# A change to a kernel

A Trainium2 kernel in raw Bass. Each change is traced through the code before it is run; then its result is given, and at the end why.

## The inputs

From the reference program:

~~~python
kernel_name = 'mk_xattn_ffn_d1_seqx_r4_fd9c96'
~~~

The reference program's inputs, by name, type and shape:

~~~text
x: float32 [4, 512, 512]
ctx_2048: float32 [4, 512, 512]
mask_BxSx4224_bf0: bool [4, 512, 1056]
L0_xattn_wq: float32 [512, 512]
L0_xattn_wk: float32 [512, 512]
L0_xattn_wv: float32 [512, 512]
L0_xattn_wo: float32 [512, 512]
L0_ffn_gate_w: float32 [64, 512]
L0_ffn_gate_up_proj: float32 [64, 512, 384]
L0_ffn_down_proj: float32 [64, 192, 512]
L0_ffn_shared_gate_w: float32 [384, 512]
L0_ffn_shared_up_w: float32 [384, 512]
L0_ffn_shared_down_w: float32 [512, 384]
~~~

## The kernel

This version passes the check below. Parts that the changes do not touch are left out, as marked.

~~~python
from contextlib import ExitStack
import numpy as np
import concourse.bass as bass
from concourse import mybir
F32 = mybir.dt.float32
F32R = mybir.dt.float32r
BF16 = mybir.dt.bfloat16
I32 = mybir.dt.int32
U32 = mybir.dt.uint32
ALU = mybir.AluOpType
ACT = mybir.ActivationFunctionType
AX = mybir.AxisListType
P = 128
B, S, D = 4, 512, 512
T = B * S
C = D // P
NT = S // P
KV = 2 * S
E, K, CAP = 64, 6, 128
I = 192
SI = 2 * I
EPS = 1e-5
SCALE = float(D) ** -0.5
ROWS = T + CAP
OVER = float(1 << 20)
BANKS = 4
FIRST = [("xnT", i) for i in range(NT)] + [("q", m) for m in range(C)] + [("k", m) for m in range(C)]
def groups_of(more):
    nxt = more * 1
    return (
        [("v", 0), ("v", 1), ("pT", 0), ("pT", 1), ("v", 2), ("pT", 2), ("pT", 3), ("v", 3)]
        + [("pT", n) for n in range(4, 2 * NT)]
        + [("xnT", 0), ("xnT", 1)] * nxt + [("av", m) for m in range(C)]
        + [("xnT", 2), ("xnT", 3)] * nxt + [("wo", i) for i in range(NT)]
        + [("q", 0), ("q", 1)] * nxt + [("x2T", i) for i in range(NT)] + [("q", 2), ("q", 3)] * nxt
        + [("logitsT", 0)] + [("k", 0)] * nxt + [("logits", 0)]
        + [("k", 1), ("k", 2), ("k", 3)] * nxt + [("pos", 0), ("pos", 1)]
    )
GROUPS = {"first": FIRST, True: groups_of(True), False: groups_of(False)}
PER = len(GROUPS[True])
assert PER % BANKS == 0 and len(FIRST) % BANKS == 0
AT = {key: {name: n for n, name in enumerate(groups)} for key, groups in GROUPS.items()}
SPLIT = {key: [g for g in groups if g[0] in ("xnT", "q", "k", "v", "pT", "av", "x2T")]
         for key, groups in GROUPS.items()}
SPLIT_AT = {key: {name: n for n, name in enumerate(groups)} for key, groups in SPLIT.items()}
FIRST_ITEMS = ["gate", "wq'", "wk'", "ctxT'", "wv'"]
ITEMS = ["ctx", "wo", "ctxT'", "wq'", "wk'", "wv'"]
WSLOT = {"wq'": 0, "wk'": 1, "wv'": 0, "wo": 1}
def place(b, key, group):
    return AT[key][group] if key == "first" else len(FIRST) + b * PER + AT[key][group]
def split_place(b, key, group):
    if key == "first":
        return SPLIT_AT[key][group]
    return len(SPLIT["first"]) + b * len(SPLIT[True]) + SPLIT_AT[key][group]
def item_place(b, key, name):
    return FIRST_ITEMS.index(name) if key == "first" else len(FIRST_ITEMS) + b * len(ITEMS) + ITEMS.index(name)
def wait_alone(eng, sem, value, passed):
    eng.wait_ge(sem, value)
    eng.sem_inc(passed, 1)
def attention_and_router(nc, ctx, t, table, x2_rows):
    def sb(name, shape, dt=F32):
        return ctx.enter_context(nc.sbuf_tensor(name, shape, dt))
    def sem(name):
        return ctx.enter_context(nc.semaphore(name))
    def pair(name, shape):
        return sb(name + "_hi", shape, F32R), sb(name + "_lo", shape, F32R)
# ... lines 67 to 84 left out
    before = sb("before", [P, P], BF16)
# ... lines 86 to 111 left out
    earlier = sb("earlier", [P, NT + 1, E], BF16)
    posk = sb("posk", [P, NT, K])
    over = sb("over", [P, NT, K])
    slotf = sb("slotf", [P, NT, K])
    slot = sb("slot", [P, NT, K], I32)
    tok = sb("tok", [P, NT])
    rows = sb("rows", [P, NT, K, 2])
    bank = ctx.enter_context(nc.psum_tensor("bank", [P, BANKS, 512], F32))
    scores = ctx.enter_context(nc.psum_tensor("scores", [P, 2, KV], F32))
# ... lines 121 to 148 left out
    pads_stored = sem("pads_stored")
    passed = sem("passed")
    block = ctx.enter_context(nc.Block())
    x_v = t["x"].rearrange("(b i p) d -> b p i d", b=B, p=P)
# ... lines 153 to 156 left out
    def flat(operand):
        return tuple(h[:, :, :].rearrange("p c n -> p (c n)") for h in operand)
    def weight(name):
        return tuple(h[:, WSLOT[name], :].rearrange("p (c n) -> p c n", n=D) for h in w)
    def item_dest(name):
        if name in WSLOT:
            return tuple(h[:, WSLOT[name], :] for h in w)
        return flat({"ctxT'": ctxT, "ctx": cx, "gate": gate}[name])
    def item_stage(b, key, name):
        parity = (FIRST_ITEMS.index(name) if key == "first"
                  else len(FIRST_ITEMS) + ITEMS.index(name)) % 2
        return stage[:, parity, 0:(C * E if name == "gate" else C * D)]
    def split_dest(group):
        kind, n = group
        if kind in ("xnT", "x2T"):
            return tuple(h[:, :, n * P:(n + 1) * P] for h in (xnT if kind == "xnT" else x2T))
        if kind == "pT":
            i, c = n // 2, (n % 2) * 4
            return tuple(h[:, c:c + 4, i * P:(i + 1) * P] for h in pT)
        to = {"q": qT, "k": kT, "v": v, "av": qT}[kind]
        return tuple(h[:, n:n + 1, :] for h in to)
    def bank_of(key, group):
        return bank[:, AT[key][group] % BANKS, :]
    def split_source(key, group):
        inner = P if group[0] in ("xnT", "x2T", "pT") else 512
        return bank_of(key, group).rearrange("p (c n) -> p c n", n=inner)
    @block.sync
    def _(sp):
        def load_item(b, key, name, source_batch=None):
            n = item_place(b, key, name)
            sp.wait_ge(item_low, n + 1)
            dst = item_stage(b, key, name)
            if name == "gate":
                src = t["gateT"]
            elif name == "ctxT'":
                src = t["ctxT"][source_batch]
            elif name == "ctx":
                dst = dst.rearrange("p (c n) -> p c n", n=D)
                src = ctx_v[source_batch]
            else:
                src = weight_source[name]
            parity = (FIRST_ITEMS.index(name) if key == "first"
                      else len(FIRST_ITEMS) + ITEMS.index(name)) % 2
            sp.dma_start(dst, src).then_inc(stage_loaded[parity], 16)
        def body(b, more):
            load_item(b, more, "ctx", b)
            load_item(b, more, "wo")
            if more:
                sp.wait_ge(group_taken, b * PER + len(FIRST) + BANKS)
                sp.dma_start(xn[:, :, :], x_v[b + 1]).then_inc(x_loaded, 16)
            sp.wait_ge(base_stored, b * 16 * NT + 16 * NT)
            sp.dma_start(res[:, :, :], x_v[b]).then_inc(res_loaded, 16)
            if more:
                for name in ("ctxT'", "wq'", "wk'"):
                    load_item(b, more, name, b + 1)
            for i in range(NT):
                sp.wait_ge(base_ready, b * NT + i + 1)
                sp.dma_start(out_v[b, i], res[:, i, :]).then_inc(base_stored, 16)
                sp.wait_ge(x2_ready, b * NT + i + 1)
                sp.dma_start(x2_v[b, i], x2[:, i, :]).then_inc(x2_stored, 16)
            if more:
                load_item(b, more, "wv'")
        sp.nop().then_inc(base_stored, 16 * NT)
        sp.dma_start(xn[:, :, :], x_v[0]).then_inc(x_loaded, 16)
        sp.wait_ge(const_ready, 1)
        for name in FIRST_ITEMS:
            load_item(0, "first", name, 0)
        pad_rows = pbuf[:, 0, 0:2 * E]
        zero_rows = pbuf[:, 1, 0:D]
        sp.dma_start(table.rearrange("(s e) b -> s (e b)", s=CAP), pad_rows).then_inc(pads_stored, 16)
        sp.dma_start(x2_rows[T:ROWS, :], zero_rows).then_inc(pads_stored, 16)
        sp.dma_start(t["out"][T:ROWS, :], zero_rows).then_inc(pads_stored, 16)
        with sp.Fori(0, B - 1) as b:
            body(b, True)
        body(B - 1, False)
        sp.wait_ge(base_stored, 16 * NT * (B + 1))
        sp.wait_ge(x2_stored, 16 * NT * B)
        sp.wait_ge(pads_stored, 48)
    @block.gpsimd
    def _(pool):
        steps = [0]
        def link(ins):
            steps[0] += 1
            ins.then_inc(pool_step, 1)
            pool.wait_ge(pool_step, steps[0])
# ... lines 242 to 262 left out
        def body(b, more):
# ... lines 264 to 266 left out
            for i in range(NT):
                pool.wait_ge(var_ready, b * (NT + 1) + 1 + (1 if more else 0) + i + 1)
                pool.tensor_tensor(rstd2[:, i:i + 1], veps2[:, i:i + 1], half[:, 0:1],
                                   ALU.pow).then_inc(rstd_ready, 1)
            wait_alone(pool, rows_ready, b + 1, passed)
            for i in range(NT):
                for k in range(K):
                    pool.indirect_dma_start(
                        out=table, out_offset=bass.IndirectOffsetOnAxis(ap=slot[:, i, k:k + 1], axis=0),
                        in_=rows[:, i, k, :], in_offset=None, bounds_check=E * CAP - 1,
                        oob_is_err=False).then_inc(scattered, 16)
# ... lines 278 to 287 left out
    def _(act):
        def high_item(b, key, name):
            n = (FIRST_ITEMS.index(name) if key == "first" else len(FIRST_ITEMS) + ITEMS.index(name))
            loads = n // 2 + 1 if key == "first" else b * (len(ITEMS) // 2) + n // 2 + 1
            act.wait_ge(stage_loaded[n % 2], loads * 16)
            act.activation(item_dest(name)[0], item_stage(b, key, name), ACT.Copy).then_inc(item_high, 1)
        def after(b, key, group):
            act.wait_ge(group_full, place(b, key, group) + 1)
        def high(b, key, group):
            after(b, key, group)
            act.activation(split_dest(group)[0], split_source(key, group), ACT.Copy).then_inc(high_done, 1)
        def body(b, more):
            def exp(i):
                act.wait_ge(negmax_ready, b * NT + i + 1)
                if i >= 2:
                    after(b, more, ("pT", 2 * (i - 2) + 1))
                act.activation(pbuf[:, i % 2, :], scores[:, i % 2, :], ACT.Exp,
                               bias=negmax[:, i:i + 1], scale=SCALE,
                               accum_out=rowsum[:, i:i + 1]).then_inc(exp_done, 1)
            def h(*groups):
                for group in groups:
                    high(b, more, group)
# ... lines 310 to 335 left out
            for i in range(NT):
# ... lines 337 to 341 left out
                act.activation(e8[:, i, :], top8[:, i, :], ACT.Exp,
                               bias=negtop[:, i:i + 1]).then_inc(router_exp, 1)
                if more and i < 3:
                    h(("k", i + 1))
            act.wait_ge(x2_stored, (b + 1) * 16 * NT)
# ... lines 347 to 361 left out
    def _(dve):
        LINKS = 54
# ... lines 364 to 366 left out
        def link(ins, alone=False):
            step[0] += 1
            ins.then_inc(vec_step, 1)
            if batch[0] is None:
                first[0] = step[0]
                dve.wait_ge(vec_step, step[0])
            elif alone:
                wait_alone(dve, vec_step, batch[0] * LINKS + first[0] + step[0], passed)
            else:
                dve.wait_ge(vec_step, batch[0] * LINKS + first[0] + step[0])
        def low_item(b, key, name):
            dve.wait_ge(item_high, item_place(b, key, name) + 1)
            hi, lo = item_dest(name)
            dve.tensor_tensor(lo, item_stage(b, key, name), hi.bitcast(F32),
                              ALU.subtract).then_inc(item_low, 1)
        def low(b, key, group):
            dve.wait_ge(high_done, split_place(b, key, group) + 1)
            hi, lo = split_dest(group)
            dve.tensor_tensor(lo, split_source(key, group), hi.bitcast(F32),
                              ALU.subtract).then_inc(group_taken, 1)
        def layernorm_stats():
            for i in range(NT):
                last = dve.bn_stats(stats[:, i, :], xn[:, i, :])
            link(last, alone=True)
            for i in range(NT):
                last = dve.bn_aggr(mv[:, i, :], stats[:, i, :])
            link(last)
            dve.tensor_scalar(veps[:, :], mv[:, :, 1], EPS, None, ALU.add).then_inc(var_ready, 1)
        def layernorm_apply():
            for i in range(NT):
                dve.tensor_scalar(xn[:, i, :], xn[:, i, :], mv[:, i, 0:1], rstd[:, i:i + 1],
                                  ALU.subtract, ALU.mult).then_inc(xn_ready, 1)
        def body(b, more):
            step[0] = 0
            batch[0] = b
            def after(group):
                dve.wait_ge(group_full, place(b, more, group) + 1)
            def l(*groups):
                for group in groups:
                    low(b, more, group)
            def maximum(i):
                dve.wait_ge(scores_full, b * NT + i + 1)
                link(dve.reduce_max(mx[:, i:i + 1], scores[:, i % 2, :], AX.X))
                dve.tensor_scalar(negmax[:, i:i + 1], mx[:, i:i + 1], -SCALE, None,
                                  ALU.mult).then_inc(negmax_ready, 1)
            def second_norm(i):
                dve.wait_ge(rstd_ready, b * (NT + 1) + 1 + (1 if more else 0) + i + 1)
                dve.tensor_scalar(x2[:, i, :], res[:, i, :], mv2[:, i, 0:1], rstd2[:, i:i + 1],
                                  ALU.subtract, ALU.mult).then_inc(x2_ready, 1)
            l(("v", 0))
            low_item(b, more, "ctx")
# ... lines 418 to 473 left out
            for i in range(NT):
# ... lines 475 to 486 left out
                dve.nop().then_inc(chosen_ready, 1)
                if more and i < 3:
                    l(("k", i + 1))
            for i in range(NT):
                after(("pos", i // 2))
                for k in range(K):
                    last = dve.scalar_tensor_tensor(
                        out=hot[:, k, :], in0=iota_e[:, :], scalar=argf[:, i, k:k + 1],
                        in1=bank_of(more, ("pos", i // 2))[:, (i % 2) * E:(i % 2 + 1) * E],
                        op0=ALU.is_equal, op1=ALU.mult, accum_out=posk[:, i, k:k + 1])
                link(last)
                if i % 2:
                    dve.nop().then_inc(group_taken, 1)
# ... lines 500 to 505 left out
            dve.wait_ge(slots_free, b + 1)
            dve.tensor_copy(slot[:, :, :], slotf[:, :, :])
            dve.tensor_copy(rows[:, :, :, 0], tok[:, :].unsqueeze(2).to_broadcast([P, NT, K]))
            link(dve.tensor_tensor(rows[:, :, :, 1], e8[:, :, 0:K],
                                   einv[:, :].unsqueeze(2).to_broadcast([P, NT, K]), ALU.mult))
            dve.nop().then_inc(rows_ready, 1)
            dve.tensor_copy(earlier[:, 0, :], earlier[:, NT, :])
            link(dve.tensor_scalar(tok[:, :], tok[:, :], float(S), None, ALU.add))
            assert step[0] == (LINKS if more else LINKS - 2), step[0]
        dve.nop().then_inc(group_taken, BANKS)
        dve.nop().then_inc(item_low, 2)
        dve.wait_ge(x_loaded, 16)
        layernorm_stats()
        for name in ("gate", "wq'"):
            low_item(0, "first", name)
        dve.wait_ge(rstd_ready, 1)
        layernorm_apply()
        low_item(0, "first", "wk'")
        for i in range(NT):
            low(0, "first", ("xnT", i))
        low_item(0, "first", "ctxT'")
        for m in range(C):
            low(0, "first", ("q", m))
        low_item(0, "first", "wv'")
        for m in range(C):
            low(0, "first", ("k", m))
        dve.wait_ge(const_ready, 2)
        with dve.Fori(0, B - 1) as b:
            body(b, True)
        body(B - 1, False)
    @block.tensor
    def _(pe):
        def cols(n, width=P):
            return slice(n * width, (n + 1) * width)
        ALL = slice(None)
        def project(b, key, *groups):
            for group in groups:
                kind, m = group
                wt = weight("w" + kind + "'")
                claim(b, key, group)
                if kind == "v":
                    terms = [(at(xnT, ALL, c, cols(m)), at(wt, ALL, c, ALL)) for c in range(C)]
                else:
                    terms = [(at(wt, ALL, c, cols(m)), at(xnT, ALL, c, ALL)) for c in range(C)]
                chain(key, group, terms)
        def at(operand, *index):
            return tuple(h[index] for h in operand)
        def claim(b, key, group):
            pe.wait_ge(group_taken, place(b, key, group) + 1)
        def taken(b, key, group):
            pe.wait_ge(group_taken, place(b, key, group) + 1 + BANKS)
        def item(b, key, name):
            pe.wait_ge(item_low, item_place(b, key, name) + 1 + 2)
        def chain(key, group, terms):
            for n, (still, moving) in enumerate(terms):
                last = product(pe, bank_of(key, group), still, moving, n == 0, n == len(terms) - 1)
            last.then_inc(group_full, 1)
        def transposes(b, key, group, source):
            claim(b, key, group)
            for j in range(4):
                last = pe.transpose(bank_of(key, group)[:, cols(j)], source[:, cols(j)], ident[:, :])
            last.then_inc(group_full, 1)
        def body(b, more):
            def scores_of(i):
                if i >= 2:
                    pe.wait_ge(exp_done, b * NT + i - 1)
                for half_, keys in ((0, ctxT), (1, kT)):
                    for c in range(C):
                        last = product(pe, scores[:, i % 2, cols(half_, S)], at(qT, ALL, c, cols(i)),
                                       at(keys, ALL, c, ALL), c == 0, c == C - 1)
                last.then_inc(scores_full, 1)
            def pT_of(i):
                pe.wait_ge(exp_done, b * NT + i + 1)
                for n in (2 * i, 2 * i + 1):
                    transposes(b, more, ("pT", n), pbuf[:, i % 2, cols(n % 2, 512)])
            def next_xnT(*tiles):
                for i in tiles:
                    pe.wait_ge(xn_ready, (b + 1) * NT + i + 1)
                    transposes(b, more, ("xnT", i), xn[:, i, :])
            pe.wait_ge(item_low, b * len(ITEMS) + len(FIRST_ITEMS) + 2)
            project(b, more, ("v", 0))
            pe.wait_ge(group_taken, b * PER + len(FIRST) + BANKS)
            scores_of(0)
            scores_of(1)
            project(b, more, ("v", 1))
            pT_of(0)
            scores_of(2)
            project(b, more, ("v", 2))
            pT_of(1)
            scores_of(3)
            project(b, more, ("v", 3))
            pT_of(2)
            pT_of(3)
            if more:
                next_xnT(0, 1)
            taken(b, more, ("pT", 2 * NT - 1))
            item(b, more, "ctx")
            for m in range(C):
                claim(b, more, ("av", m))
                chain(more, ("av", m), [(at(cx if c < C else v, ALL, c % C, cols(m)), at(pT, ALL, c, ALL))
                                        for c in range(2 * C)])
            if more:
                next_xnT(2, 3)
            taken(b, more, ("av", C - 1))
            item(b, more, "wo")
            wo = weight("wo")
            for i in range(NT):
                claim(b, more, ("wo", i))
                chain(more, ("wo", i), [(at(qT, ALL, c, cols(i)), at(wo, ALL, c, ALL)) for c in range(C)])
            if more:
                taken(b, more, ("xnT", NT - 1))
                item(b, more, "wq'")
                project(b, more, ("q", 0), ("q", 1))
            for i in range(NT):
                pe.wait_ge(x2_ready, b * NT + i + 1)
                transposes(b, more, ("x2T", i), x2[:, i, :])
            if more:
                project(b, more, ("q", 2), ("q", 3))
            taken(b, more, ("x2T", NT - 1))
            claim(b, more, ("logitsT", 0))
            for c in range(C):
                last = product(pe, bank_of(more, ("logitsT", 0))[0:E, :], at(gate, ALL, c, ALL),
                               at(x2T, ALL, c, ALL), c == 0, c == C - 1)
            last.then_inc(group_full, 1)
            if more:
                item(b, more, "wk'")
                project(b, more, ("k", 0))
            pe.wait_ge(logitsT_ready, b + 1)
            transposes(b, more, ("logits", 0), xn[:, 0, :])
            if more:
                project(b, more, ("k", 1), ("k", 2), ("k", 3))
            for i in range(NT):
                if i % 2 == 0:
                    pe.wait_ge(chosen_ready, b * NT + i + 2)
                    claim(b, more, ("pos", i // 2))
                pos = bank_of(more, ("pos", i // 2))[:, cols(i % 2, E)]
                pe.matmul(pos, before[:, :], chosen_b[:, i, :], start=True, stop=False)
                last = pe.matmul(pos, ones[:, :], earlier[:, i, :], start=False, stop=True)
                if i % 2:
                    last.then_inc(group_full, 1)
        pe.wait_ge(const_ready, 2)
        for i in range(NT):
            pe.wait_ge(xn_ready, i + 1)
            transposes(0, "first", ("xnT", i), xn[:, i, :])
        taken(0, "first", ("xnT", NT - 1))
        item(0, "first", "wq'")
        project(0, "first", *[("q", m) for m in range(C)])
        item(0, "first", "wk'")
        project(0, "first", *[("k", m) for m in range(C)])
        with pe.Fori(0, B - 1) as b:
            body(b, True)
        body(B - 1, False)
def product(pe, out, still, moving, first, last):
    pe.matmul(out, still[0], moving[0], start=first, stop=False)
    pe.matmul(out, still[0], moving[1], start=False, stop=False)
    return pe.matmul(out, still[1], moving[0], start=False, stop=last)
def experts(nc, ctx, t, table, x2_rows):
    def sb(name, shape, dt=F32):
        return ctx.enter_context(nc.sbuf_tensor(name, shape, dt))
    def sem(name):
        return ctx.enter_context(nc.semaphore(name))
    def pair(name, shape):
        return sb(name + "_hi", shape, F32R), sb(name + "_lo", shape, F32R)
    U = 4
    SETS, STEPS = U + 1, U + 2
    ROUNDS = E // U
    assert ROUNDS == T // P
    GU = C * 2 * I
    HP = 2 * P
    RAW = 4
    PIECES = 3
    XGT = (0, 1, 0, 1, 2)
    gu_raw = sb("gu_raw", [P, RAW, GU])
    dn_raw = sb("dn_raw", [P, RAW, 2 * D])
    gu = pair("gu", [P, U, GU])
    sgu = pair("sgu", [P, 2, GU])
    dn = sb("dn_hi", [P, U, 2 * D], F32R), sb("dn_lo", [P, U, D], F32R)
    sdn = sb("sdn_hi", [P, 2, 2 * D], F32R), sb("sdn_lo", [P, 2, D], F32R)
    tab = sb("tab", [P, E, 2])
    own = sb("own", [P, ROUNDS])
    idx_all = sb("idx_all", [P, E + ROUNDS], I32)
    idx_in = sb("idx_in", [P, SETS], I32)
    idx_out = sb("idx_out", [P, SETS], I32)
    xg = sb("xg", [P, SETS, D])
    xgT = pair("xgT", [P, 3, D])
    silu = sb("silu", [P, 2, I])
    hid = sb("hid", [P, 2, HP])
    hidT = pair("hidT", [P, 2, HP])
    eo = sb("eo", [P, SETS, D])
    ident = sb("ident_e", [P, P])
    ps_xgT = ctx.enter_context(nc.psum_tensor("ps_xgT", [P, 2, 512], F32))
    ps_gu = ctx.enter_context(nc.psum_tensor("ps_gu", [P, 2, 512], F32))
    ps_hidT = ctx.enter_context(nc.psum_tensor("ps_hidT", [P, 2, 512], F32))
    ps_dn = ctx.enter_context(nc.psum_tensor("ps_dn", [P, 2, 512], F32))
    raw_loaded = [sem(f"raw_loaded{i}") for i in range(RAW)]
    gathered = [sem(f"gathered{i}") for i in range(SETS)]
    tab_loaded = sem("tab_loaded")
    own_ready = sem("own_ready")
    idx_ready = sem("idx_ready")
    ident_step = sem("ident_step")
    idx_copied = sem("idx_copied")
    weights_high = sem("weights_high")
    weights_split = sem("weights_split")
    xgT_full = sem("xgT_full")
    xgT_high = sem("xgT_high")
    xgT_low = sem("xgT_low")
    gu_full = sem("gu_full")
    silu_ready = sem("silu_ready")
    hid_made = sem("hid_made")
    hidT_full = sem("hidT_full")
    hidT_high = sem("hidT_high")
    hidT_low = sem("hidT_low")
    dn_full = sem("dn_full")
    eo_ready = sem("eo_ready")
    added = sem("added")
    rows_added = sem("rows_added")
    passed = sem("passed_e")
    block = ctx.enter_context(nc.Block())
    def run(eng, step):
        with eng.Fori(0, ROUNDS - 1) as j:
            for q in range(STEPS):
                step(j, q, 2 * STEPS)
        for q in range(STEPS):
            step(ROUNDS - 1, q, STEPS - 1 - q)
    def later(j, q, d):
        return j + (q + d) // STEPS, (q + d) % STEPS
    def new_rows(q, d, behind):
        return behind >= d and (q + d) % STEPS != U + 1
    def rows_of(q):
        return min(q, U)
    def hidden_step(j, q):
        return j * STEPS + q
    FIRST_WEIGHTS = [("shared", 0), ("shared", 1)] + [("expert", u) for u in range(U)]
    def weights_at(e):
        return e + 2
    def raw_slot(u):
        return (u + 2) % RAW
    def split_target(kind, n):
        to_gu, to_dn = (sgu, sdn) if kind == "shared" else (gu, dn)
        return tuple(h[:, n, :] for h in to_gu), tuple(h[:, n, :] for h in to_dn)
    def pieces_of(j, q):
        return [(p % PIECES, j + 1, p // PIECES) for p in (2 * q, 2 * q + 1)]
    def gu_part(part):
        return slice(part * GU // 2, (part + 1) * GU // 2)
    @block.sync
    def _(sp):
        def load(kind, e, slot, order=None):
            if order is not None:
                sp.wait_ge(weights_split, (order - RAW + 1) * PIECES)
            guv, dnv = ((t["gate_up"][e], t["down"][e]) if kind == "expert"
                        else (t["shared_gate_up"][e], t["shared_down"][e]))
            sp.dma_start(gu_raw[:, slot, :].rearrange("p (c n) -> p c n", n=2 * I),
                         guv.rearrange("(c p) n -> p c n", p=P)).then_inc(raw_loaded[slot], 16)
            sp.dma_start(dn_raw[:, slot, 0:D], dnv[0:P, :]).then_inc(raw_loaded[slot], 16)
            sp.dma_start(dn_raw[0:I - P, slot, D:2 * D], dnv[P:I, :]).then_inc(raw_loaded[slot], 16)
        sp.dma_start(tab[:, :, :].rearrange("p e b -> p (e b)"),
                     table.rearrange("(s e) b -> s (e b)", s=CAP)).then_inc(tab_loaded, 16)
        for m, (kind, n) in enumerate(FIRST_WEIGHTS):
            load(kind, n, m % RAW, m if m >= RAW else None)
        def step(j, q, behind):
            if q < U and behind > STEPS:
                e = (j + 1) * U + q
                load("expert", e, raw_slot(q), weights_at(e))
        run(sp, step)
    @block.gpsimd
    def _(pool):
        pool.iota(own[:, :], [[P, ROUNDS]], base=0, channel_multiplier=1,
                  allow_small_or_imprecise_dtypes=True).then_inc(own_ready, 1)
        pool.memset(ident[:, :], 0.0).then_inc(ident_step, 1)
        pool.wait_ge(ident_step, 1)
        pool.affine_select(out=ident[:, :], in_=ident[:, :], compare_op=ALU.not_equal, fill=1.0,
                           base=0, pattern=[[-1, P]], channel_multiplier=1).then_inc(ident_step, 1)
        pool.nop().then_inc(rows_added, SETS)
        def column(j, i):
            return j * U + i if i < U else j + E
        def gather(j, i, copies):
            pool.tensor_copy(idx_in[:, i:i + 1], idx_all[:, bass.ds(column(j, i), 1)]).then_inc(idx_copied, 1)
            wait_alone(pool, idx_copied, copies, passed)
            pool.indirect_dma_start(
                out=xg[:, i, :], out_offset=None, in_=x2_rows,
                in_offset=bass.IndirectOffsetOnAxis(ap=idx_in[:, i:i + 1], axis=0)).then_inc(gathered[i], 16)
        def copy_idx_out(j, i, copies):
            pool.tensor_copy(idx_out[:, i:i + 1], idx_all[:, bass.ds(column(j, i), 1)]).then_inc(idx_copied, 1)
            wait_alone(pool, idx_copied, copies, passed)
        pool.wait_ge(idx_ready, 1)
        for i in range(SETS):
            gather(0, i, i + 1)
        copy_idx_out(0, 0, SETS + 1)
        def step(j, q, behind):
            if q == U:
                return
            i = rows_of(q)
            r = j * SETS + i
            in_loop = behind > STEPS
            copies = SETS + 1 + (2 * r if in_loop else 2 * (ROUNDS - 1) * SETS + i)
            wait_alone(pool, eo_ready, r + 1 + 3, passed)
            pool.indirect_dma_start(
                out=t["out"], out_offset=bass.IndirectOffsetOnAxis(ap=idx_out[:, i:i + 1], axis=0),
                in_=eo[:, i, :], in_offset=None, compute_op=ALU.add).then_inc(added, 16)
            if in_loop:
                gather(j + 1, i, copies + 1)
                copies = copies + 1
            if in_loop or i < U:
                copy_idx_out(j + (i + 1) // SETS, (i + 1) % SETS, copies + 1)
            pool.wait_ge(added, (r + 1) * 16)
            pool.sem_inc(rows_added, 1)
        run(pool, step)
    @block.scalar
    def _(act):
        def piece(kind, n, part, slot, loads):
            to_gu, to_dn = split_target(kind, n)
            if part == 0:
                act.wait_ge(raw_loaded[slot], loads * 48)
            if part < 2:
                act.activation(to_gu[0][:, gu_part(part)], gu_raw[:, slot, gu_part(part)],
                               ACT.Copy).then_inc(weights_high, 1)
            else:
                act.activation(to_dn[0][:, 0:D], dn_raw[:, slot, 0:D], ACT.Copy)
                act.activation(to_dn[0][0:I - P, D:2 * D], dn_raw[0:I - P, slot, D:2 * D],
                               ACT.Copy).then_inc(weights_high, 1)
        def pieces_first(*numbers):
            for m in numbers:
                for part in range(PIECES):
                    piece(*FIRST_WEIGHTS[m], part, m % RAW, m // RAW + 1)
        def high_xgT(j, q):
            i = rows_of(q)
            act.wait_ge(xgT_full, j * SETS + i + 1)
            act.activation(xgT[0][:, XGT[i], :], ps_xgT[:, i % 2, :], ACT.Copy).then_inc(xgT_high, 1)
        def high_hidT(j, q):
            act.wait_ge(hidT_full, hidden_step(j, q) + 1)
            act.activation(hidT[0][:, q % 2, :], ps_hidT[:, q % 2, 0:HP], ACT.Copy).then_inc(hidT_high, 1)
        def gate(j, q):
            act.wait_ge(gu_full, hidden_step(j, q) + 1)
            act.activation(silu[:, q % 2, :], ps_gu[:, q % 2, 0:I], ACT.Silu).then_inc(silu_ready, 1)
        pieces_first(0, 1, 2)
        high_xgT(0, 0)
        high_xgT(0, 1)
        gate(0, 0)
        pieces_first(3)
        high_xgT(0, 2)
        gate(0, 1)
        high_xgT(0, 3)
        high_hidT(0, 0)
        pieces_first(4, 5)
        def step(j, q, behind):
            if behind >= 1:
                high_hidT(*later(j, q, 1))
            if q != U:
                i = rows_of(q)
                act.wait_ge(dn_full, j * SETS + i + 1)
                act.wait_ge(rows_added, j * SETS + i + 1)
                scale = tab[:, bass.ds(j * U + q, 1), 1] if q < U else 1.0
                act.activation(eo[:, i, :], ps_dn[:, i % 2, :], ACT.Copy, scale=scale).then_inc(eo_ready, 1)
            if behind > STEPS:
                for part, jj, u in pieces_of(j, q):
                    piece("expert", u, part, raw_slot(u), jj + (u + 2) // RAW + 1)
            if behind >= 2:
                gate(*later(j, q, 2))
            if new_rows(q, 4, behind):
                high_xgT(*later(j, q, 4))
        run(act, step)
    @block.vector
    def _(dve):
        dve.nop().then_inc(eo_ready, 3)
        dve.wait_ge(own_ready, 1)
        dve.tensor_copy(idx_all[:, E:E + ROUNDS], own[:, :])
        dve.wait_ge(tab_loaded, 16)
        dve.tensor_copy(idx_all[:, 0:E], tab[:, :, 0]).then_inc(idx_ready, 1)
        def subtract(lo, x, hi):
            return dve.tensor_tensor(lo, x, hi.bitcast(F32), ALU.subtract)
        def piece(kind, n, part, slot, order):
            to_gu, to_dn = split_target(kind, n)
            dve.wait_ge(weights_high, order * PIECES + part + 1)
            if part < 2:
                last = subtract(to_gu[1][:, gu_part(part)], gu_raw[:, slot, gu_part(part)],
                                to_gu[0][:, gu_part(part)])
            else:
                subtract(to_dn[1], dn_raw[:, slot, 0:D], to_dn[0][:, 0:D])
                last = subtract(to_dn[0][I - P:P, D:2 * D], dn_raw[0:I - P, slot, D:2 * D],
                                to_dn[0][0:I - P, D:2 * D])
            last.then_inc(weights_split, 1)
        def pieces_first(*numbers):
            for m in numbers:
                for part in range(PIECES):
                    piece(*FIRST_WEIGHTS[m], part, m % RAW, m)
        def low_xgT(j, q):
            i = rows_of(q)
            dve.wait_ge(xgT_high, j * SETS + i + 1)
            subtract(xgT[1][:, XGT[i], :], ps_xgT[:, i % 2, :], xgT[0][:, XGT[i], :]).then_inc(xgT_low, 1)
        def low_hidT(j, q):
            dve.wait_ge(hidT_high, hidden_step(j, q) + 1)
            subtract(hidT[1][:, q % 2, :], ps_hidT[:, q % 2, 0:HP], hidT[0][:, q % 2, :]).then_inc(hidT_low, 1)
        def up(j, q):
            dve.wait_ge(silu_ready, hidden_step(j, q) + 1)
            dve.tensor_tensor(hid[:, q % 2, 0:I], silu[:, q % 2, :], ps_gu[:, q % 2, I:2 * I], ALU.mult)
            dve.tensor_tensor(hid[:, q % 2, I:HP], silu[:, q % 2, P:I], ps_gu[:, q % 2, I + P:2 * I],
                              ALU.mult).then_inc(hid_made, 1)
        pieces_first(0, 1, 2)
        low_xgT(0, 0)
        low_xgT(0, 1)
        up(0, 0)
        pieces_first(3)
        low_xgT(0, 2)
        up(0, 1)
        low_xgT(0, 3)
        low_hidT(0, 0)
        pieces_first(4, 5)
        def step(j, q, behind):
            if behind >= 1:
                low_hidT(*later(j, q, 1))
            pieces = [(u, part, raw_slot(u), weights_at(jj * U + u)) for part, jj, u in pieces_of(j, q)]
            if behind > STEPS:
                piece("expert", *pieces[0])
            if behind >= 2:
                up(*later(j, q, 2))
            if behind > STEPS:
                piece("expert", *pieces[1])
            if new_rows(q, 4, behind):
                low_xgT(*later(j, q, 4))
        run(dve, step)
    @block.tensor
    def _(pe):
        def cols(n, width=P):
            return slice(n * width, (n + 1) * width)
        def weights(q):
            kind, n = ("expert", q) if q < U else ("shared", q - U)
            return split_target(kind, n)
        def wait_for_pieces(j, q, pieces):
            pe.wait_ge(weights_split, (weights_at(j * U + q) if q < U else q - U) * PIECES + pieces)
        def transpose_rows(j, q):
            i = rows_of(q)
            pe.wait_ge(gathered[i], (j + 1) * 16)
            for c in range(C):
                last = pe.transpose(ps_xgT[:, i % 2, cols(c)], xg[:, i, cols(c)], ident[:, :])
            last.then_inc(xgT_full, 1)
        def gate_up(j, q):
            i = rows_of(q)
            pe.wait_ge(xgT_low, j * SETS + i + 1)
            wait_for_pieces(j, q, 2)
            w_gu, _ = weights(q)
            for c in range(C):
                last = product(pe, ps_gu[:, q % 2, 0:2 * I], [h[:, XGT[i], cols(c)] for h in xgT],
                               [h[:, cols(c, 2 * I)] for h in w_gu], c == 0, c == C - 1)
            last.then_inc(gu_full, 1)
        def transpose_hidden(j, q):
            pe.wait_ge(hid_made, hidden_step(j, q) + 1)
            for c in range(2):
                last = pe.transpose(ps_hidT[:, q % 2, cols(c)], hid[:, q % 2, cols(c)], ident[:, :])
            last.then_inc(hidT_full, 1)
        def down(j, q):
            i = rows_of(q)
            pe.wait_ge(hidT_low, hidden_step(j, q) + 1)
            wait_for_pieces(j, q, PIECES)
            pe.wait_ge(eo_ready, j * SETS + i + (3, 1, 2, 2, 2)[i])
            out = ps_dn[:, i % 2, :]
            (h_hi, h_lo), (w_hi, w_lo) = [h[:, q % 2, :] for h in hidT], weights(q)[1]
            product(pe, out, (h_hi[:, 0:P], h_lo[:, 0:P]), (w_hi[:, 0:D], w_lo), q != U + 1, False)
            pe.matmul(out, h_hi[:, P:HP], w_hi[:, D:2 * D], start=False, stop=False)
            last = pe.matmul(out, h_lo[0:I - P, P:HP], w_hi[0:I - P, D:2 * D], start=False, stop=q != U)
            if q != U:
                last.then_inc(dn_full, 1)
        pe.wait_ge(ident_step, 2)
        transpose_rows(0, 0)
        transpose_rows(0, 1)
        gate_up(0, 0)
        transpose_rows(0, 2)
        gate_up(0, 1)
        transpose_rows(0, 3)
        transpose_hidden(0, 0)
        def step(j, q, behind):
            down(j, q)
            if behind >= 1:
                transpose_hidden(*later(j, q, 1))
            if behind >= 2:
                gate_up(*later(j, q, 2))
            if new_rows(q, 4, behind):
                transpose_rows(*later(j, q, 4))
        run(pe, step)
def build(nc, t):
    table = nc.dram_tensor("table", (E * CAP, 2), F32, kind="Internal").ap()
    x2_rows = nc.dram_tensor("x2_rows", (ROWS, D), F32, kind="Internal").ap()
    with ExitStack() as ctx:
        attention_and_router(nc, ctx, t, table, x2_rows)
    with ExitStack() as ctx:
        experts(nc, ctx, t, table, x2_rows)
def kernel(x, ctx_2048, mask_BxSx4224_bf0, L0_xattn_wq, L0_xattn_wk, L0_xattn_wv, L0_xattn_wo,
           L0_ffn_gate_w, L0_ffn_gate_up_proj, L0_ffn_down_proj, L0_ffn_shared_gate_w,
           L0_ffn_shared_up_w, L0_ffn_shared_down_w):
    import concourse.bacc as bacc
    from concourse.bass_utils import run_bass_kernel_spmd
    def chunked(w):
        n = w.shape[1]
        return np.ascontiguousarray(w.reshape(-1, P, n).transpose(1, 0, 2).reshape(P, -1))
    def arr(a):
        return np.asarray(a)
    context = arr(ctx_2048)
    arrays = {
        "x": np.ascontiguousarray(arr(x).reshape(T, D)),
        "ctx": np.ascontiguousarray(context.reshape(T, D)),
        "ctxT": np.stack([chunked(context[b].T) for b in range(B)]),
        "wqT": chunked(arr(L0_xattn_wq).T),
        "wkT": chunked(arr(L0_xattn_wk).T),
        "wvT": chunked(arr(L0_xattn_wv).T),
        "woT": chunked(arr(L0_xattn_wo).T),
        "gateT": chunked(arr(L0_ffn_gate_w).T),
        "shared_gate_up": np.stack([np.concatenate(
            [arr(L0_ffn_shared_gate_w)[h * I:(h + 1) * I].T, arr(L0_ffn_shared_up_w)[h * I:(h + 1) * I].T],
            axis=1) for h in range(2)]),
        "shared_down": np.ascontiguousarray(arr(L0_ffn_shared_down_w).T).reshape(2, I, D),
        "gate_up": np.ascontiguousarray(arr(L0_ffn_gate_up_proj)),
        "down": np.ascontiguousarray(arr(L0_ffn_down_proj)),
    }
    nc = bacc.Bacc("TRN2", target_bir_lowering=False, num_devices=1)
    t = {name: nc.dram_tensor(name + "_in", a.shape, mybir.dt.from_np(a.dtype), kind="ExternalInput").ap()
         for name, a in arrays.items()}
    t["out"] = nc.dram_tensor("out_rows", (ROWS, D), F32, kind="ExternalOutput").ap()
    build(nc, t)
    r = run_bass_kernel_spmd(nc, [{name + "_in": a for name, a in arrays.items()}], core_ids=[0])
    return r.results[0]["out_rows"][0:T].reshape(B, S, D)
~~~

## The check

Each version is built for the chip and then run in the instruction-level simulator with its race detector on. The run must end, and the outputs must be finite and agree with the reference within bounds. A version can fail by a data race, a semaphore race, a deadlock, NaN or inf, wrong values, a read of memory that it has not written, or a refusal by the build. The simulator fills memory that was never written with NaN and refuses most reads of bytes that still belong to an earlier tile.

## Change 1, to the kernel above

~~~diff
--- before.py
+++ after.py
@@ -706,6 +706,7 @@
     idx_copied = sem("idx_copied")
     weights_high = sem("weights_high")
     weights_split = sem("weights_split")
+    lower_rows = sem("lower_rows")
     xgT_full = sem("xgT_full")
     xgT_high = sem("xgT_high")
     xgT_low = sem("xgT_low")
@@ -752,6 +753,7 @@
         def load(kind, e, slot, order=None):
             if order is not None:
                 sp.wait_ge(weights_split, (order - RAW + 1) * PIECES)
+                sp.wait_ge(lower_rows, order - RAW + 1)
             guv, dnv = ((t["gate_up"][e], t["down"][e]) if kind == "expert"
                         else (t["shared_gate_up"][e], t["shared_down"][e]))
             sp.dma_start(gu_raw[:, slot, :].rearrange("p (c n) -> p c n", n=2 * I),
@@ -787,10 +789,17 @@
         def copy_idx_out(j, i, copies):
             pool.tensor_copy(idx_out[:, i:i + 1], idx_all[:, bass.ds(column(j, i), 1)]).then_inc(idx_copied, 1)
             wait_alone(pool, idx_copied, copies, passed)
+        def lower(kind, n, slot, order):
+            to_hi = split_target(kind, n)[1][0]
+            wait_alone(pool, weights_high, (order + 1) * PIECES, passed)
+            pool.tensor_tensor(to_hi[I - P:P, D:2 * D], dn_raw[0:I - P, slot, D:2 * D],
+                               to_hi[0:I - P, D:2 * D].bitcast(F32), ALU.subtract).then_inc(lower_rows, 1)
         pool.wait_ge(idx_ready, 1)
         for i in range(SETS):
             gather(0, i, i + 1)
         copy_idx_out(0, 0, SETS + 1)
+        for m in range(len(FIRST_WEIGHTS) - 1):
+            lower(*FIRST_WEIGHTS[m], m % RAW, m)
         def step(j, q, behind):
             if q == U:
                 return
@@ -807,6 +816,11 @@
                 copies = copies + 1
             if in_loop or i < U:
                 copy_idx_out(j + (i + 1) // SETS, (i + 1) % SETS, copies + 1)
+            if q == 0:
+                lower("expert", U - 1, raw_slot(U - 1), weights_at(j * U + U - 1))
+            elif in_loop and q != 2:
+                u = q // 2
+                lower("expert", u, raw_slot(u), weights_at((j + 1) * U + u))
             pool.wait_ge(added, (r + 1) * 16)
             pool.sem_inc(rows_added, 1)
         run(pool, step)
@@ -856,11 +870,14 @@
                 act.wait_ge(rows_added, j * SETS + i + 1)
                 scale = tab[:, bass.ds(j * U + q, 1), 1] if q < U else 1.0
                 act.activation(eo[:, i, :], ps_dn[:, i % 2, :], ACT.Copy, scale=scale).then_inc(eo_ready, 1)
+            pieces = [("expert", u, part, raw_slot(u), jj + (u + 2) // RAW + 1)
+                      for part, jj, u in pieces_of(j, q)]
             if behind > STEPS:
-                for part, jj, u in pieces_of(j, q):
-                    piece("expert", u, part, raw_slot(u), jj + (u + 2) // RAW + 1)
+                piece(*pieces[0])
             if behind >= 2:
                 gate(*later(j, q, 2))
+            if behind > STEPS:
+                piece(*pieces[1])
             if new_rows(q, 4, behind):
                 high_xgT(*later(j, q, 4))
         run(act, step)
@@ -880,13 +897,11 @@
                 last = subtract(to_gu[1][:, gu_part(part)], gu_raw[:, slot, gu_part(part)],
                                 to_gu[0][:, gu_part(part)])
             else:
-                subtract(to_dn[1], dn_raw[:, slot, 0:D], to_dn[0][:, 0:D])
-                last = subtract(to_dn[0][I - P:P, D:2 * D], dn_raw[0:I - P, slot, D:2 * D],
-                                to_dn[0][0:I - P, D:2 * D])
+                last = subtract(to_dn[1], dn_raw[:, slot, 0:D], to_dn[0][:, 0:D])
             last.then_inc(weights_split, 1)
         def pieces_first(*numbers):
             for m in numbers:
-                for part in range(PIECES):
+                for part in range(PIECES - (m == len(FIRST_WEIGHTS) - 1)):
                     piece(*FIRST_WEIGHTS[m], part, m % RAW, m)
         def low_xgT(j, q):
             i = rows_of(q)
@@ -913,13 +928,16 @@
         def step(j, q, behind):
             if behind >= 1:
                 low_hidT(*later(j, q, 1))
-            pieces = [(u, part, raw_slot(u), weights_at(jj * U + u)) for part, jj, u in pieces_of(j, q)]
-            if behind > STEPS:
-                piece("expert", *pieces[0])
+            def piece_of(part, jj, u):
+                piece("expert", u, part, raw_slot(u), weights_at(jj * U + u))
+            if q == 0:
+                piece_of(PIECES - 1, j, U - 1)
+            elif behind > STEPS:
+                piece_of(*pieces_of(j, q - 1)[1])
             if behind >= 2:
                 up(*later(j, q, 2))
             if behind > STEPS:
-                piece("expert", *pieces[1])
+                piece_of(*pieces_of(j, q)[0])
             if new_rows(q, 4, behind):
                 low_xgT(*later(j, q, 4))
         run(dve, step)
@@ -956,6 +974,7 @@
             i = rows_of(q)
             pe.wait_ge(hidT_low, hidden_step(j, q) + 1)
             wait_for_pieces(j, q, PIECES)
+            pe.wait_ge(lower_rows, (weights_at(j * U + q) if q < U else q - U) + 1)
             pe.wait_ge(eo_ready, j * SETS + i + (3, 1, 2, 2, 2)[i])
             out = ps_dn[:, i % 2, :]
             (h_hi, h_lo), (w_hi, w_lo) = [h[:, q % 2, :] for h in hidT], weights(q)[1]
~~~

### Trace

1. The diff, hunk by hunk (U=4, RAW=4, PIECES=3, STEPS=6, SETS=5, ROUNDS=16).
- New semaphore `lower_rows`.
- SP `load`: a second wait, `lower_rows >= order - RAW + 1`, before refilling a raw slot.
- Pool: new `lower`, which waits on `weights_high`, subtracts `dn_raw[0:64, slot, D:2D]` minus `dn_hi[0:64, D:2D]` into `dn_hi[64:128, D:2D]`, and increments `lower_rows`. The prologue calls it for orders 0..4.
- Pool `step`: `lower` at q=0 (expert 3, this round) and, in the loop, at q=1,3,5.
- ACT `step`: second piece moved after `gate`.
- DVE `piece`: lower subtract removed; the prologue drops the last piece of order 5.
- DVE `step`: pieces shifted half a step later.
- PE `down`: new wait on `lower_rows`.

2. Piece numbering. `pieces_of(j,q)` gives p=2q, 2q+1, part p%3, u=p//3, order 4(j+1)+2+u. ACT's piece p of round j brings `weights_high` to 18+12j+p+1. DVE's prologue now ends at 17. Round 0: q=0 does order 5 part 2 (18), then p0 (19); step q does p=2q-1, then p=2q; p11 falls to q=0 of the next round as `piece_of(2, j, 3)`, order 4j+5. The last round does only that piece, total 18+180=198. The sequence of increments is unchanged, so `weights_split` values keep their meaning.

3. `lower_rows` numbering. Prologue: orders 0..4, count 5. Round j: q=0 order 4j+5; q=1 u=0 order 4j+6; q=3 u=1 order 4j+7; q=4 returns early; q=5 u=2 order 4j+8. Orders are consecutive, so the count after order o is o+1, which matches PE's `order + 1`. The last round adds order 65, count 66, and `down(15,3)` needs 66. SP's last load, order 65, needs 62.

4. Deadlock in the prologue? Pool's `lower` for order 4 needs `weights_high >= 15`. ACT's `pieces_first(4, 5)` needs loads 4 and 5, which need `weights_split` 3 and 6 and `lower_rows` 1 and 2. Those lowers need `weights_high` 3 and 6, given by `pieces_first(0, 1, 2)`. The gathers ACT depends on precede the lowers on Pool. `lower(5)` needs 18, all from ACT's prologue. No cycle forms.

5. Deadlock in the loop, Pool side? `lower` at q=1 needs ACT's p2 (ACT step 1, before `gate`); q=3 needs p5 (ACT step 2); q=5 needs p8 (ACT step 4). Before those, ACT waits on `rows_added >= j*5+i+1`, preloaded with 5, so on the previous round's Pool steps, which are complete without them. p2 needs load 4j+6: `lower_rows >= 4j+3` and `weights_split` for order 4j+2, both from round j-1. p3 (ACT step 1) needs load 4j+7, thus order 4j+3, also round j-1. p6 (ACT step 3) needs order 4j+4, lowered at Pool (j-1,5). p9 (ACT step 4) needs order 4j+5, lowered at Pool (j,0), which needs only eo(j,0) and ACT's p11 of round j-1.

6. PE side. `down(j+1,u)` needs lowers from Pool (j,1), (j,3), (j,5), and `down(j,3)` the one from (j,0); each depends on earlier PE steps only. `gate_up` for expert 0 of round j+1 is issued in PE step 4 and needs p1, done at DVE step 1. Expert 1 needs p4 (DVE step 2), expert 2 needs p7 (DVE step 4, issued in PE (j+1,0)), expert 3 needs p10 (DVE step 5). `down(j,3)` needs p11 from DVE (j,0). DVE's waits on ACT pieces now point at earlier ACT positions; ACT's `gate` waits on DVE pieces only through PE's `gate_up`, on those of earlier DVE steps. Every wait is reachable.

7. Race: ACT overwriting `gu_hi` that PE still reads? ACT has no direct wait; its step q begins with `high_hidT(later(j,q,1))`, waiting on `hidT_full`, which PE raises after `down(j,q)` and `gate_up(j,q+1)`. Matmuls complete in program order, as the Trainium skill, "TensorE: Matmul & The Clock Gate", states. p0,p1 (q=0) write gu[0]; p3 (q=1) gu[1]; p6 (q=3) gu[2]; p9 (q=4) gu[3]. All old readers are done. `dn_hi`: p2 (u0, q=1), p5 (u1, q=2), p8 (u2, q=4), p11 (u3, q=5) follow `down(j,u)`. Moving the second piece later keeps these orders.

8. Race: Pool's write of `dn_hi[64:128, u, D:2D]` against `pe.matmul(out, h_hi[:, P:HP], w_hi[:, D:2 * D], ...)` of `down(j,u)`? Pool waits for ACT's part-2 piece of the new order, and ACT issued that after waiting on `hidT_full` beyond `down(j,u)`. The chain PE, ACT, Pool closes it. The next read is behind `pe.wait_ge(lower_rows, ...)`.

9. Race: ACT's write of `dn_hi[0:64, u, D:2D]` for order o+4 against Pool's read for order o? ACT's part 0 of o+4 waits on `raw_loaded`, and that load waited on `lower_rows >= o+1`. The same SP wait orders the refill of `dn_raw` after Pool's read. Pool's read of `dn_raw` follows the DMA through ACT's `raw_loaded` wait and `weights_high`. DVE now touches only columns 0:D and `dn_lo`, disjoint from Pool's bytes. DVE's writes of the lo halves still wait on the matching `weights_high` value.

10. Semaphore races? `lower_rows` has one producer, and between two lowers stand `pool.wait_ge(added, ...)` or, in the prologue, `wait_alone`, which does not wait for the earlier lower. The Trainium skill, "GPSIMD Engine Reference", warns that consecutive Pool instructions are no barrier between cores, but each core runs its instructions first-in first-out and completion needs all eight, so lower o completes before lower o+1. `weights_high` gains a second waiter with exact values, single producer ACT. `passed` is only incremented. Pool's neighbours (`idx_out` copies, DMA issues) share no bytes with `lower`.

11. Operand legality. All three operands are in SBUF, so the PSUM ban on GPSIMD is not touched. Both inputs start at partition 0. The output starts at partition 64, so data crosses from cores 0..3's partitions to those of cores 4..7. The same page says that core k works on its own 16 partitions for ordinary elementwise work, which raises the question whether this shift is legal on Pool; the Trainium skill does not say that the build refuses it, and for elementwise work it names a start-partition check only for inputs. The output dtype is float32r; the skill does not say whether Pool may write it. These two points stay open as risks. The written values are the same subtraction on the same bytes, and rows 0:64 of `dn_raw[.., D:2D]` are loaded by the third DMA.

12. Weighing. Counts, cycles and memory orderings all close on printed lines. No fault is certain. The open risk is a refusal of the Pool `tensor_tensor` for its shifted float32r output; nothing printed establishes it. The riskiest new access is Pool's write to `dn_hi[64:128, u, D:2D]`, closed by `wait_alone(pool, weights_high, (order + 1) * PIECES, passed)` before it and `pe.wait_ge(lower_rows, ...)` after it. The forecast is a pass, with a build refusal as the next most likely outcome.

Verdict before the run: it passes the check (chance of passing: 66 in 100).

### Result

The version failed with a data race.

~~~text
RaceCondition: Serialization hazard (Pool instruction with Q7 core 0 writing SBUF partitions 64-79 then Pool instruction with Q7 core 4 writing SBUF partitions 64-79): the earlier instruction is Pool instruction #152 and engine Pool is only synchronized with Pool instructions through #150 when the current instruction issues; two Q7 cores both reading, or both writing, the same 16 SBUF partitions at the same time can corrupt data and hang the Pool engine (seen on trn2 hardware). Make the Pool engine wait for the earlier instruction's completion before it issues the current one.
Earlier instruction:
I-2962 :  PL TensorTensor out=[dt.float32r@dn_hi_set+264704:[[4096, 64], [1, 512]]] in=[dt.float32@dn_raw_set+512:[[4096, 64], [1, 512]], dt.float32@dn_hi_set+2560:[[4096, 64], [1, 512]]] op=AluOpType.subtract  update:S[lower_rows]++1
Current instruction:
I-2977 :  PL TensorCopy out=[dt.int32@idx_in_set:[[5, 128], [1, 1]]] in=[dt.int32@idx_all_set:R[Pool_tmp_2984][[80, 128], [1, 1]]]  update:S[idx_copied]++1
~~~

## Trying a fix

Pool's #152 is a `lower`: its output offset 264704 is 64*4096 + 2560, which is `dn_hi[64:128, 2, D:2 * D]`, so it is expert 2, and its place just ahead of I-2977 makes it the prologue's order 4. Cores are counted from the operand's start, so core 0 writes partitions 64-79. The current instruction is `gather`'s 128-partition `tensor_copy` into `idx_in` column 0, where core 4 writes them. Before it only `eo_ready` is waited for, which through `down(0, 0)` covers order 2, hence #150. Step 10 compared bytes only. The added `lower` sets this off by returning without a wait. The lowers at q = 0, 1, 3 and 5 have the same slip, since `added` counts DMAs. A wait for `lower_rows` inside `lower` supplies completion at every call.

~~~diff
--- before.py
+++ after.py
@@ -795,4 +795,5 @@
             pool.tensor_tensor(to_hi[I - P:P, D:2 * D], dn_raw[0:I - P, slot, D:2 * D],
                                to_hi[0:I - P, D:2 * D].bitcast(F32), ALU.subtract).then_inc(lower_rows, 1)
+            wait_alone(pool, lower_rows, order + 1, passed)
         pool.wait_ge(idx_ready, 1)
         for i in range(SETS):
~~~

Orders run 0 to 65 without a gap, so `order + 1` is exactly the count after each `lower`, and no later Pool copy can issue while one runs. Copies ahead of a `lower` are already awaited through `idx_copied`. The wait depends only on Pool's own issued instruction, so it adds no cycle. `passed` gains 66 increments and nobody waits on it. What remains is a second fault later in the run, such as Pool's float32r values or an ordering not yet reached. Chance of passing: 86 in 100.

The patched version passed the check.

The pass confirms that Pool's wait on `lower_rows` removes the reported hazard; the patched version was not run on a chip. It is a cure and keeps the subtract on Pool. The calls at q = 0, 1, 3 and 5 are mended by the same line, though no run tested them alone. It gives up any overlap of a `lower` with the Pool instructions behind it, prologue neighbours included, where the core mapping is the same and the last call's wait would do.

## Why change 1 failed

The rule comes from the message: two Q7 cores must not both write, or both read, the same 16 partitions at once, whatever the bytes. Before the change the shifted subtract ran on DVE, and each index copy on Pool was followed by `wait_alone` on `idx_copied`. On trn2, such a meeting has been seen to corrupt data and hang the engine; whether the cores meet depends on timing, and this version was not run on a chip.

The trace in hindsight. Step 10 went wrong: "Pool's neighbours (`idx_out` copies, DMA issues) share no bytes with `lower`." It assumed that disjoint bytes suffice, omitted the `idx_in` copy in `gather`, and applied the cited no-barrier warning only to the order of increments.

Step 11 said that "data crosses from cores 0..3's partitions to those of cores 4..7" but asked only about legality. A map of cores to fixed partitions misses the point: the cores are counted from the operand's start partition, so cores 0..3 themselves write partitions 64-127 here.

Step 12's closing lines order the write against ACT and PE, not against Pool's own next copies. The build refusal that it ranked second did not occur: the patched version keeps the shifted float32r `tensor_tensor` and passes. The counts 198, 66 and 62 in steps 2 and 3 hold.

To carry over. When a change puts on Pool an instruction with an operand that starts on a different partition than those of the Pool instructions behind it, check that a wait on that instruction's completion or an explicit drain stands on Pool before its next instruction in which a different Q7 core writes (or, for an input, reads) the same 16 partitions, even in another tensor.
